# A change to a kernel

A Trainium2 kernel in Tile. Each change is traced through the code before it is run; then its result is given, and at the end why.

## The inputs

From the reference program:

~~~python
kernel_name = 'mk_decoder_preln_d1_seqx_r8_d90bc3'
~~~

The reference program's inputs, by name, type and shape:

~~~text
x: float32 [64, 64, 128]
ctx_1024: float32 [64, 64, 128]
L0_attn_W_DQ: float32 [128, 32]
L0_attn_b_DQ: float32 [32]
L0_attn_W_UQ: float32 [32, 1024]
L0_attn_b_UQ: float32 [1024]
L0_attn_W_DKV: float32 [128, 32]
L0_attn_b_DKV: float32 [32]
L0_attn_W_UK: float32 [32, 1024]
L0_attn_b_UK: float32 [1024]
L0_attn_W_UV: float32 [32, 1024]
L0_attn_b_UV: float32 [1024]
L0_attn_W_QR: float32 [32, 256]
L0_attn_b_QR: float32 [256]
L0_attn_W_KR: float32 [128, 32]
L0_attn_b_KR: float32 [32]
L0_attn_W_O: float32 [1024, 128]
L0_attn_b_O: float32 [128]
L0_xattn_Wg: float32 [128, 8]
L0_xattn_bg: float32 [8]
L0_xattn_W1: float32 [8, 128, 512]
L0_xattn_b1: float32 [8, 512]
L0_xattn_W2: float32 [8, 512, 128]
L0_xattn_b2: float32 [8, 128]
L0_ffn_gate_w: float32 [32, 128]
L0_ffn_gate_bias: float32 [32]
L0_ffn_w_gate: float32 [32, 64, 128]
L0_ffn_w_up: float32 [32, 64, 128]
L0_ffn_w_down: float32 [32, 128, 64]
L0_ffn_sh_gate: float32 [128, 128]
L0_ffn_sh_up: float32 [128, 128]
L0_ffn_sh_down: float32 [128, 128]
~~~

## The kernel

This version passes the check below.

~~~python
import math
from contextlib import ExitStack
import concourse.bass as bass
import concourse.tile as tile
from concourse import mybir
from concourse.masks import make_identity
from concourse._compat import with_exitstack
F32 = mybir.dt.float32
F32R = mybir.dt.float32r
BF16 = mybir.dt.bfloat16
I32 = mybir.dt.int32
U32 = mybir.dt.uint32
DRAM = bass.MemoryType.DRAM
AF = mybir.ActivationFunctionType
ALU = mybir.AluOpType
AX = mybir.AxisListType
PSUM = bass.MemoryType.PSUM
P = 128
D = 128
B, S = 64, 64
TOK = B * S
TB = 512
NBLK = TOK // TB
NB = TB // S
NT = TB // P
NTT = TOK // P
H = 8
NQ = H // 2
DC = 32
DK = DC + 1
KA = DC + 2 * DK
HG = 3
NG = (H + HG - 1) // HG
EX = 8
TOPK = 2
XT = 512
XC = XT // P
NX = (TOPK * TOK + EX * (XT - 1)) // XT
FC = 4
ER = 32
NCH = ER // 2
GR = 8
EPS = 1e-5
NEVER = -3.0e38
@with_exitstack
def decoder_kernel(ctx: ExitStack, tc: tile.TileContext, a: dict, out: bass.AP):
    nc = tc.nc
    wp = ctx.enter_context(tc.tile_pool(name="weights", bufs=1))
    sm = ctx.enter_context(tc.tile_pool(name="small", bufs=1))
    dram = ctx.enter_context(tc.tile_pool(name="dram", bufs=1, space=DRAM))
    def load(pool, name, shape, src=None, eng=None):
        t = pool.tile(shape, F32, tag=name, name=name)
        (eng or nc.sync).dma_start(out=t, in_=a[name] if src is None else src)
        return t
    def in_tiles(ap, blk):
        return ap[blk * TB : (blk + 1) * TB, :].rearrange("(n p) d -> p n d", p=P)
    xs = wp.tile([P, NTT, D], F32, tag="xs", name="xs")
    def xblk(blk):
        return xs[:, blk * NT : (blk + 1) * NT, :]
    nc.sync.dma_start(out=xblk(0), in_=in_tiles(a["x"], 0))
    ident = wp.tile([P, P], F32, tag="ident", name="ident")
    make_identity(nc, ident)
    neg_half = wp.tile([P, NT], F32, tag="neg_half", name="neg_half")
    nc.gpsimd.memset(neg_half, -0.5)
    def per_row(ap, shape):
        return ap.unsqueeze(ap.ndim).to_broadcast(shape)
    def pair(pool, name, shape):
        return [pool.tile(shape, F32R, tag=name + x, name=name + x) for x in "hl"]
    def split(hi, lo, src, hi_eng=None, lo_eng=None):
        if hi_eng is nc.vector:
            nc.vector.tensor_copy(hi, src)
        else:
            nc.scalar.copy(hi, src)
        (lo_eng or nc.vector).tensor_tensor(lo, src, hi, ALU.subtract)
    def mm3(out, w, x, start, stop):
        nc.tensor.matmul(out, lhsT=w[0], rhs=x[0], start=start, stop=False)
        nc.tensor.matmul(out, lhsT=w[0], rhs=x[1], start=False, stop=False)
        nc.tensor.matmul(out, lhsT=w[1], rhs=x[0], start=False, stop=stop)
    def moments(x):
        nt = x.shape[1]
        stats = sm.tile([P, NT, 6], F32, tag="stats", name="stats", bufs=2)
        mv = sm.tile([P, NT, 2], F32, tag="mv", name="mv", bufs=3)
        for n in range(nt):
            nc.vector.bn_stats(stats[:, n, :], x[:, n, :])
            nc.vector.bn_aggr(mv[:, n, :], stats[:, n, :])
        ve = sm.tile([P, NT], F32, tag="ve", name="ve", bufs=2)
        nc.vector.tensor_scalar(ve[:, 0:nt], mv[:, 0:nt, 1], EPS, None, ALU.add)
        rstd = sm.tile([P, NT], F32, tag="rstd", name="rstd", bufs=3)
        nc.gpsimd.tensor_tensor(rstd[:, 0:nt], ve[:, 0:nt], neg_half[:, 0:nt], ALU.pow)
        return mv, rstd
    def scaled(x, mv, rstd, pool, tag, bufs):
        xn = pool.tile([P, x.shape[1], D], F32, tag=tag, name=tag, bufs=bufs)
        for n in range(x.shape[1]):
            nc.vector.tensor_scalar(xn[:, n, :], x[:, n, :], mv[:, n, 0:1], rstd[:, n : n + 1], ALU.subtract, ALU.mult)
        return xn
    def scaled_act(x, mv, rstd, pool, tag, bufs):
        n = x.shape[1]
        off = sm.tile([P, NT], F32, tag="off", name="off", bufs=2)
        nc.vector.scalar_tensor_tensor(off[:, 0:n], mv[:, 0:n, 0], -1.0, rstd[:, 0:n], ALU.mult, ALU.mult)
        xn = pool.tile([P, n, D], F32, tag=tag, name=tag, bufs=bufs)
        for i in range(n):
            nc.scalar.activation(
                xn[:, i, :], x[:, i, :], AF.Identity, bias=off[:, i : i + 1], scale=rstd[:, i : i + 1]
            )
        return xn
    def transposed(src, ps, tag, cols=NT):
        pt = ps.tile([D, cols * P], F32, tag=tag, name="pt")
        for n in range(cols):
            nc.tensor.transpose(pt[:, n * P : (n + 1) * P], src[:, n, :], ident)
        return pt
    def transposed_back(yT, ps, tag, cols=NT):
        pt = ps.tile([P, cols, D], F32, tag=tag, name="pt")
        for n in range(cols):
            nc.tensor.transpose(pt[:, n, :], yT[:, n * P : (n + 1) * P], ident)
        return pt
    def drain(g):
        for _ in g:
            pass
    def together(main, n_main, side, n_side):
        done = 0
        for i, _ in enumerate(main):
            while side is not None and done < (i + 1) * n_side / n_main:
                if next(side, "end") == "end":
                    side = None
                done += 1
        if side is not None:
            drain(side)
    slots = dram.tile([NX * XT, D], F32, tag="slots", name="slots")
    results = dram.tile([NX * XT, D], F32, tag="results", name="results")
    xw = dram.tile([EX, P, 4, FC * P], F32, tag="xw", name="xw")
    slot = [wp.tile([P, NTT], U32, tag=f"slot{k}", name=f"slot{k}") for k in range(TOPK)]
    weight = [wp.tile([P, NTT], F32, tag=f"weight{k}", name=f"weight{k}") for k in range(TOPK)]
    expert = wp.tile([P, NX], I32, tag="expert", name="expert")
    tri = wp.tile([P, EX * EX], F32, tag="tri", name="tri")
    ctx_a = ExitStack()
    wa = ctx_a.enter_context(tc.tile_pool(name="attn_w", bufs=1))
    aa = ctx_a.enter_context(tc.tile_pool(name="attn_a", bufs=2))
    ps = ctx_a.enter_context(tc.tile_pool(name="ps_attn", bufs=2, space=PSUM))
    rt = ctx_a.enter_context(tc.tile_pool(name="route", bufs=1))
    ctx_p = ExitStack()
    prep = ctx_p.enter_context(tc.tile_pool(name="prep", bufs=1))
    w_in = load(wa, "w_in", [P, KA + P + 3])
    w_cq, w_z = w_in[:, 0:KA], w_in[:, KA : KA + P]
    b_cq, b_z, b_v = (w_in[:, KA + P + i : KA + P + i + 1] for i in range(3))
    w_qk = load(prep, "w_qk", [P, H * (KA + DC + 1)])
    w_uq = w_qk[:, 0 : H * KA].rearrange("p (h c) -> p h c", c=KA)
    w_uk = w_qk[:, H * KA : H * (KA + DC)].rearrange("p (h c) -> p h c", c=DC)
    b_uk = w_qk[:, H * (KA + DC) :]
    m = prep.tile([P, H, KA], F32, tag="m_f", name="m_f")
    for r in (DC, 3 * DC):
        nc.sync.dma_start(out=m[r : r + DC], in_=a["w_qr"])
    nc.sync.dma_start(out=xblk(1), in_=in_tiles(a["x"], 1))
    own = load(prep, "own", [HG * DK, HG])
    w_vo = load(prep, "w_vo", [P, H * (S + D + 1)])
    w_uv = w_vo[:, 0 : H * S].rearrange("p (h c) -> p h c", c=S)
    w_o = w_vo[:, H * S : H * (S + D)].rearrange("p (h c) -> p h c", c=D)
    b_uv = w_vo[:, H * (S + D) :]
    b_o = load(prep, "b_o", [1, D])
    m_hl = pair(wa, "m", [P, H, DK])
    ms_hl = pair(prep, "ms", [P, H, KA])
    vo = wa.tile([S + 1, NQ, D], F32, tag="vo", name="vo")
    b_k = wa.tile([HG * DK, NG], F32, tag="b_k", name="b_k")
    bs_k = prep.tile([KA, H], F32, tag="bs_k", name="bs_k")
    def groups():
        return [(g, HG * g, min(HG, H - HG * g)) for g in range(NG)]
    def prepare_keys():
        for i in range(2):
            hs = slice(i * H // 2, (i + 1) * H // 2)
            pm = ps.tile([DC, H // 2, KA], F32, tag="a", name="pm")
            for h in range(H // 2):
                g = i * H // 2 + h
                nc.tensor.matmul(pm[:, h, :], lhsT=w_uk[:, g, :], rhs=w_uq[:, g, :], start=True, stop=True)
            nc.vector.tensor_copy(m[0:DC, hs], pm)
            nc.scalar.copy(m[2 * DC : 3 * DC, hs], pm)
        split(*ms_hl, m)
        pb = ps.tile([KA, H], F32, tag="d", name="pbs")
        for h in range(H):
            nc.tensor.matmul(pb[:, h : h + 1], lhsT=w_uq[:, h, :], rhs=b_uk[:, h : h + 1], start=True, stop=True)
        nc.vector.tensor_copy(bs_k, pb)
    def prepare_more_keys():
        once = slice(DC, DC + DK)
        for t, ts in zip(m_hl, ms_hl):
            nc.gpsimd.tensor_copy(t, ts[:, :, once])
        w1q = prep.tile([P, H, DK], F32, tag="w1q", name="w1q")
        nc.gpsimd.tensor_copy(w1q, w_uq[:, :, once])
        pb = ps.tile([HG * DK, NG, HG], F32, tag="d", name="pb")
        for g, h, n in groups():
            nc.tensor.matmul(
                pb[0 : n * DK, g, 0:n], lhsT=w1q[:, h : h + n, :].rearrange("p h c -> p (h c)"),
                rhs=b_uk[:, h : h + n], start=True, stop=True,
            )
        for g, h, n in groups():
            t = prep.tile([HG * DK, HG], F32, tag="b_own", name="b_own", bufs=NG)
            nc.vector.tensor_tensor(t[0 : n * DK, 0:n], pb[0 : n * DK, g, 0:n], own[0 : n * DK, 0:n], ALU.mult)
            nc.vector.tensor_reduce(b_k[0 : n * DK, g : g + 1], t[0 : n * DK, 0:n], AX.X, ALU.add)
    def prepare_values():
        pv = ps.tile([S, NQ, D], F32, tag="a", name="pv")
        for q in range(NQ):
            for j in range(2):
                h = 2 * q + j
                nc.tensor.matmul(pv[:, q, :], lhsT=w_uv[:, h, :], rhs=w_o[:, h, :], start=j == 0, stop=j == 1)
        nc.scalar.copy(vo[0:S], pv)
        pb = ps.tile([1, D], F32, tag="d", name="pbx")
        for h in range(H):
            nc.tensor.matmul(pb, lhsT=b_uv[:, h : h + 1], rhs=w_o[:, h, :], start=h == 0, stop=False)
        for q in range(NQ):
            nc.tensor.matmul(pb, lhsT=b_v[0:S], rhs=vo[0:S, q, :], start=False, stop=q == NQ - 1)
        nc.vector.tensor_tensor(vo[S : S + 1, 0, :], pb, b_o, ALU.add)
    UB = 2
    units = [[0], [1]] + [[b, b + 1] for b in range(2, NBLK, UB)]
    cq2, zb2 = [], []
    kz2 = [wa.tile([KA, H, UB * NB, S], F32R, tag="kz0", name="kz0")]
    for k in range(2):
        cq2.append(wa.tile([KA, UB * NB, 2, S], F32R, tag=f"cq{k}", name=f"cq{k}"))
        zb2.append(wa.tile([P, UB * NB, 2, DC], F32, tag=f"zb{k}", name=f"zb{k}"))
    def blank(k, eng):
        eng.memset(cq2[k].bitcast(F32)[:, :, 1, :], 0.0)
        eng.memset(zb2[k], 0.0)
    az3 = [wa.tile([S + 1, NQ, P], F32, tag=f"az{k}", name=f"az{k}") for k in range(3)]
    def place(blk):
        return (0 if blk < 2 else blk // UB % 2), blk % UB * NB
    def keys(unit):
        n = len(unit)
        k, s0 = place(unit[0])
        cq, zb = cq2[k], zb2[k]
        xT = aa.tile([D, UB, TB], F32, tag="xT", name="xT", bufs=1)
        z = aa.tile([P, UB, TB], F32R, tag="z", name="z", bufs=1)
        for i, blk in enumerate(unit):
            x = xblk(blk)
            mv, rstd = moments(x)
            yield
            xn = scaled_act(x, mv, rstd, aa, "xn", 1)
            pt = transposed(xn, ps, "a")
            nc.scalar.copy(xT[:, i], pt)
            yield
            seqs = slice(s0 + i * NB, s0 + (i + 1) * NB)
            pq = ps.tile([KA, NB, S], F32, tag="a", name="pq")
            nc.tensor.matmul(pq.rearrange("p b t -> p (b t)"), lhsT=w_cq, rhs=xT[:, i], start=True, stop=True)
            nc.scalar.activation(cq[:, seqs, 0, :], pq, AF.Identity, bias=b_cq[0:KA])
            nc.vector.scalar_tensor_tensor(
                cq[0:DC, seqs, 0, :], pq[0:DC], b_cq[0:DC], cq[0:DC, seqs, 0, :], ALU.add, ALU.subtract
            )
            pz = ps.tile([P, TB], F32, tag="a", name="pz")
            nc.tensor.matmul(pz, lhsT=w_z, rhs=xT[:, i], start=True, stop=True)
            nc.scalar.activation(z[:, i], pz, AF.Identity, bias=b_z)
            nc.vector.scalar_tensor_tensor(z[S:P, i], pz[S:P], b_z[S:P], z[S:P, i], ALU.add, ALU.subtract)
            yield
            pv = ps.tile([P, NT, DC], F32, tag="d", name="pv")
            for t in range(NT):
                nc.tensor.matmul(
                    pv[:, t, :], lhsT=xT[:, i, t * P : (t + 1) * P], rhs=w_z[:, 0:DC], start=True, stop=True
                )
            for o in range(2):
                for j in range(2):
                    nc.scalar.copy(
                        zb[j * S : (j + 1) * S, s0 + i * NB + o : s0 + (i + 1) * NB : 2, j, :], pv[o * S : (o + 1) * S]
                    )
            yield
        if n == 1:
            kz = kz2[k]
            for h in range(H):
                pk = ps.tile([KA, NB, S], F32, tag="a", name="pks")
                o = pk.rearrange("p b t -> p (b t)")
                nc.tensor.matmul(o, lhsT=ms_hl[0][:, h, :], rhs=z[:, 0], start=True, stop=False)
                nc.tensor.matmul(o, lhsT=ms_hl[1][0:S, h, :], rhs=z[0:S, 0], start=False, stop=True)
                t = kz[:, h, s0 : s0 + NB, :]
                nc.scalar.activation(t, pk, AF.Identity, bias=bs_k[:, h : h + 1])
                r = slice(2 * DC, KA - 1)
                nc.vector.scalar_tensor_tensor(t[r], pk[r], bs_k[r, h : h + 1], t[r], ALU.add, ALU.subtract)
                if h % 2:
                    yield
            return
        kz = kz2[k]
        for g, h0, hn in groups():
            rows = hn * DK
            kk = [aa.tile([HG * DK, UB, TB], F32R, tag=f"kk{x}", name=f"kk{x}", bufs=3) for x in "hl"]
            for i in range(n):
                pk = ps.tile([HG * DK, TB], F32, tag="a", name="pk")
                w = [t[:, h0 : h0 + hn, :].rearrange("p h c -> p (h c)") for t in m_hl]
                nc.tensor.matmul(pk[0:rows], lhsT=w[0], rhs=z[:, i], start=True, stop=False)
                nc.tensor.matmul(pk[0:rows], lhsT=w[1][0:S], rhs=z[0:S, i], start=False, stop=True)
                b = b_k[0:rows, g : g + 1]
                nc.scalar.activation(kk[0][0:rows, i], pk[0:rows], AF.Identity, bias=b)
                nc.vector.scalar_tensor_tensor(
                    kk[1][0:rows, i], pk[0:rows], b, kk[0][0:rows, i], ALU.add, ALU.subtract
                )
                if i < n - 1:
                    yield
            seqs = slice(s0, s0 + n * NB)
            for j in range(hn):
                for r0, width, src in ((0, DC, kk[0]), (DC, DK, kk[0]), (DC + DK, DK, kk[1])):
                    nc.sync.dma_start(
                        out=kz[r0 : r0 + width, h0 + j, seqs, :].rearrange("c b t -> c (b t)").bitcast(F32),
                        in_=src[j * DK : j * DK + width, 0:n].rearrange("c i t -> c (i t)").bitcast(F32),
                    )
            yield
    scale = 1.0 / math.sqrt(D + DC)
    prs, ats, atTs, x_mv, xns = {}, {}, {}, {}, {}
    def scores(t):
        k, s0 = place(t // NT)
        s0 += t % NT * 2
        prs[t] = ps.tile([P, H, S], F32, tag="b", name="pr")
        for i in range(2):
            nc.tensor.matmul(
                prs[t], lhsT=cq2[k].rearrange("p b k t -> p (b k t)")[:, (2 * s0 + i) * S : (2 * s0 + i + 2) * S],
                rhs=kz2[k][:, :, s0 + i, :], start=i == 0, stop=i == 1,
            )
    def relative(t):
        shape = [P, H, S]
        pr = prs.pop(t)
        mx = sm.tile([P, H], F32, tag="amx", name="amx", bufs=2)
        nc.vector.tensor_reduce(mx, pr, AX.X, ALU.max)
        ats[t] = aa.tile(shape, F32, tag="at", name="at", bufs=4)
        nc.vector.tensor_tensor(ats[t], pr, per_row(mx, shape), ALU.subtract)
    def exponent(t):
        nc.scalar.activation(ats[t], ats[t], AF.Exp, scale=scale)
    def weighted(t):
        den = sm.tile([P, H], F32, tag="aden", name="aden", bufs=2)
        nc.vector.tensor_reduce(den, ats[t], AX.X, ALU.add)
        nc.vector.reciprocal(den, den)
        nc.gpsimd.tensor_tensor(ats[t], ats[t], per_row(den, [P, H, S]), ALU.mult)
    def turned(t):
        pt = ps.tile([P, NQ, P], F32, tag="c", name="pt_at")
        at = ats.pop(t)
        for q in range(NQ):
            nc.tensor.transpose(pt[:, q, :], at[:, 2 * q : 2 * q + 2, :].rearrange("p h t -> p (h t)"), ident)
        atTs[t] = aa.tile([P, NQ, P], F32, tag="atT", name="atT")
        nc.scalar.copy(atTs[t], pt)
    def values(t):
        k, s0 = place(t // NT)
        s0 += t % NT * 2
        pu = ps.tile([S, NQ, P], F32, tag="c", name="pu")
        atT = atTs.pop(t)
        for i in range(2):
            r = slice(i * S, (i + 1) * S)
            nc.tensor.matmul(
                pu[:, :, r], lhsT=zb2[k][:, s0 + i].rearrange("p j c -> p (j c)"), rhs=atT[:, :, r],
                start=True, stop=True,
            )
        nc.scalar.copy(az3[t % 3][0:S], pu)
    def added(t):
        az = az3[t % 3]
        po = ps.tile([P, D], F32, tag="d", name="po")
        for q in range(NQ):
            r = slice(0, S + 1 if q == 0 else S)
            nc.tensor.matmul(po, lhsT=az[r, q, :], rhs=vo[r, q, :], start=q == 0, stop=q == NQ - 1)
        nc.vector.tensor_tensor(xs[:, t, :], po, xs[:, t, :], ALU.add)
    sent = []
    def send(t):
        last = t >= NTT - NT
        xn = xns[t if last else t // NT * NT]
        for k in range(TOPK):
            i = nc.gpsimd.indirect_dma_start(
                out=slots[:, :], out_offset=bass.IndirectOffsetOnAxis(ap=slot[k][:, t : t + 1], axis=0),
                in_=xn[:, 0 if last else t % NT, :], in_offset=None,
            )
            for j in sent:
                tc.declare_no_dep(i.ins, j.ins, reason="every slot is written once")
            sent.append(i)
    def routing():
        wg = load(rt, "wg", [D, EX])
        bg = load(rt, "bg", [P, EX], a["bg"].partition_broadcast(P))
        nc.sync.dma_start(out=tri, in_=a["tri"].partition_broadcast(P))
        tri_b = rt.tile([P, P], BF16, tag="tri_b", name="tri_b")
        ones_b = rt.tile([P, P], BF16, tag="ones_b", name="ones_b")
        nc.gpsimd.memset(ones_b, 1.0)
        nc.gpsimd.memset(tri_b, 1.0)
        nc.gpsimd.affine_select(
            out=tri_b, in_=tri_b, compare_op=ALU.is_gt, fill=0.0, base=0, pattern=[[1, P]], channel_multiplier=-1
        )
        count = rt.tile([P, 32], F32, tag="count", name="count")
        nc.gpsimd.iota(count, [[1, 32]], channel_multiplier=0, allow_small_or_imprecise_dtypes=True)
        zero = rt.tile([P, D], F32, tag="zero", name="zero")
        nc.gpsimd.memset(zero, 0.0)
        shape = [P, NTT, EX]
        lg = rt.tile(shape, F32, tag="lg", name="lg")
        for blk in range(NBLK):
            cx = rt.tile([D, TB], F32, tag="ctx", name="ctx", bufs=3)
            nc.sync.dma_start(out=cx, in_=a["ctxT"][:, blk * TB : (blk + 1) * TB])
            pl = ps.tile([P, NT, EX], F32, tag="d", name="pl")
            for n in range(NT):
                nc.tensor.matmul(pl[:, n, :], lhsT=cx[:, n * P : (n + 1) * P], rhs=wg, start=True, stop=True)
            s = slice(blk * NT, (blk + 1) * NT)
            nc.vector.tensor_tensor(lg[:, s], pl, bg.unsqueeze(1).to_broadcast([P, NT, EX]), ALU.add)
            yield
        for i in range(NX):
            nc.sync.dma_start(
                out=slots[i * XT : (i + 1) * XT, :].rearrange("(p r) d -> p r d", p=P),
                in_=zero.unsqueeze(1).to_broadcast([P, XC, D]),
            )
        top = rt.tile(shape, F32, tag="top8", name="top8")
        idx = rt.tile(shape, U32, tag="idx8", name="idx8")
        for n in range(NTT):
            nc.vector.max(top[:, n, :], lg[:, n, :])
            nc.vector.max_index(idx[:, n, :], top[:, n, :], lg[:, n, :])
            if n % 8 == 7:
                yield
        ex = rt.tile([P, NTT], F32, tag="ex", name="ex")
        nc.vector.tensor_tensor(ex, top[:, :, 1], top[:, :, 0], ALU.subtract)
        nc.scalar.activation(ex, ex, AF.Exp)
        nc.vector.tensor_scalar(weight[0], ex, 1.0, None, ALU.add)
        nc.vector.reciprocal(weight[0], weight[0])
        nc.vector.tensor_tensor(weight[1], ex, weight[0], ALU.mult)
        best = rt.tile([P, TOPK, NTT], F32, tag="best2", name="best2")
        one = [rt.tile(shape, F32, tag=f"one{k}", name=f"one{k}") for k in range(TOPK)]
        numbers = count[:, 0:EX].unsqueeze(1).to_broadcast(shape)
        for k in range(TOPK):
            nc.vector.tensor_copy(best[:, k, :], idx[:, :, k])
            nc.vector.tensor_tensor(one[k], numbers, per_row(best[:, k, :], shape), ALU.is_equal)
        mask = rt.tile(shape, BF16, tag="mask", name="mask")
        nc.vector.tensor_tensor(mask, one[0], one[1], ALU.add)
        yield
        pp = ps.tile(shape, F32, tag="d", name="pp")
        nc.tensor.matmul(
            pp.rearrange("p n e -> p (n e)"), lhsT=tri_b, rhs=mask.rearrange("p n e -> p (n e)"),
            start=True, stop=False,
        )
        for s in range(1, NTT):
            nc.tensor.matmul(
                pp[:, s:].rearrange("p n e -> p (n e)"), lhsT=ones_b,
                rhs=mask[:, 0 : NTT - s].rearrange("p n e -> p (n e)"), start=False, stop=s == NTT - 1,
            )
        mine = rt.tile([P, EX], F32, tag="mine", name="mine")
        nc.vector.tensor_reduce(mine, mask.rearrange("p n e -> p e n"), AX.X, ALU.add)
        mine_b = rt.tile([P, EX], BF16, tag="mine_b", name="mine_b")
        nc.vector.tensor_copy(mine_b, mine)
        pn = ps.tile([P, EX], F32, tag="d", name="pn")
        nc.tensor.matmul(pn, lhsT=ones_b, rhs=mine_b, start=True, stop=True)
        yield
        square = [P, EX, EX]
        full = rt.tile([P, EX], F32, tag="full", name="full")
        nc.vector.tensor_scalar(full, count[:, 0:EX], float(XT), None, ALU.mult)
        t8 = rt.tile(square, F32, tag="t8", name="t8")
        tiles = rt.tile([P, EX], F32, tag="tiles", name="tiles")
        nc.vector.tensor_copy(tiles, pn)
        nc.vector.tensor_tensor(t8, per_row(tiles, square), full.unsqueeze(1).to_broadcast(square), ALU.is_gt)
        nc.vector.tensor_reduce(tiles, t8, AX.X, ALU.add)
        base = rt.tile([P, EX], F32, tag="base", name="base")
        nc.vector.tensor_tensor(
            t8, tri.rearrange("p (e j) -> p e j", j=EX), tiles.unsqueeze(1).to_broadcast(square), ALU.mult
        )
        nc.vector.tensor_reduce(base, t8, AX.X, ALU.add)
        nc.vector.tensor_tensor(tiles, tiles, base, ALU.add)
        past = rt.tile([P, NX, EX], F32, tag="past", name="past")
        nc.vector.tensor_tensor(
            past, per_row(count[:, 0:NX], [P, NX, EX]), tiles.unsqueeze(1).to_broadcast([P, NX, EX]), ALU.is_ge
        )
        ef = rt.tile([P, NX], F32, tag="ef", name="ef")
        nc.vector.tensor_reduce(ef, past, AX.X, ALU.add)
        nc.vector.tensor_scalar(expert, ef, float(EX - 1), None, ALU.min)
        nc.vector.tensor_scalar(base, base, float(XT), None, ALU.mult)
        pos = rt.tile(shape, F32, tag="pos", name="pos")
        nc.vector.tensor_tensor(pos, pp, base.unsqueeze(1).to_broadcast(shape), ALU.add)
        yield
        for k in range(TOPK):
            nc.vector.tensor_tensor(one[k], one[k], pos, ALU.mult)
            nc.vector.tensor_reduce(best[:, k, :], one[k], AX.X, ALU.add)
            nc.vector.tensor_copy(slot[k], best[:, k, :])
        yield
    def expert_weights():
        for e in range(EX):
            for k in range(2):
                st = stg.tile([P, FC * P], F32, tag="st", name="st", bufs=2)
                if k == 0:
                    nc.sync.dma_start(out=st, in_=a["w1"][e])
                else:
                    nc.sync.dma_start(
                        out=st.rearrange("p (c d) -> p c d", d=D), in_=a["w2"][e].rearrange("(c p) d -> p c d", p=P)
                    )
                w = stg.tile([P, 2, FC * P], F32R, tag="wsp", name="wsp", bufs=2)
                split(w[:, 0], w[:, 1], st)
                nc.sync.dma_start(out=xw[e, :, 2 * k : 2 * k + 2, :], in_=w.bitcast(F32))
                yield
    idle = prep.tile([P, TB], BF16, tag="idle", name="idle")
    nc.vector.memset(idle, 0.0)
    warm = ps.tile([P, TB], F32, tag="b", name="warm")
    for i in range(12):
        nc.tensor.matmul(warm, lhsT=idle[:, 0:P], rhs=idle, start=True, stop=True)
    blank(0, nc.vector)
    first = keys(units[0])
    for i in range(2):
        next(first)
    prepare_keys()
    drain(first)
    blank(1, nc.gpsimd)
    for k in range(3):
        nc.gpsimd.memset(az3[k][S : S + 1, 0, :], 1.0)
    scores(0)
    route = routing()
    next(route)
    prepare_values()
    nc.sync.dma_start(
        out=xs[:, 2 * NT :, :], in_=a["x"][2 * TB :, :].rearrange("(n p) d -> p n d", p=P)
    )
    experts = expert_weights()
    todo = []
    routed = False
    side, unit = None, 1
    lag = 6
    nkeys = {1: 4 + H // 2, UB: (4 + NG) * UB}
    for t in range(NTT + lag):
        blk = t // NT
        if t == NT:
            prepare_more_keys()
            ctx_p.close()
            stg = ctx_a.enter_context(tc.tile_pool(name="staged", bufs=1))
            kz2.append(stg.tile([KA, H, UB * NB, S], F32R, tag="kz1", name="kz1"))
        if side is None and unit < len(units) and t >= units[unit - 1][0] * NT + (2 if unit > 2 else 0):
            side = keys(units[unit])
            left = NT * len(units[unit - 1])
            per = nkeys[len(units[unit])] / (left * (0.8 if unit == 1 else 0.4))
            done = want = 0
            unit += 1
        def some(part):
            nonlocal side, done, want
            if side is None:
                return
            want += per * part
            while done < want and side is not None:
                done += 1
                if next(side, "end") == "end":
                    side = None
        if 0 <= t - 1 < NTT:
            weighted(t - 1)
        if t < NTT:
            relative(t)
        if 0 <= t - 2 < NTT:
            turned(t - 2)
        some(0.34)
        if t < NTT:
            exponent(t)
        if 0 <= t - 3 < NTT:
            values(t - 3)
        some(0.33)
        if 0 <= t - 4 < NTT:
            added(t - 4)
            b, i = (t - 4) // NT, (t - 4) % NT
            if b == NBLK - 1:
                x = xs[:, t - 4 : t - 3, :]
                x_mv[t - 4] = moments(x)
            elif i == NT - 1:
                x_mv[b * NT] = moments(xblk(b))
        if t - 5 in x_mv or (t - 5) - NT + 1 in x_mv:
            i = min(x_mv)
            n = 1 if i >= NTT - NT else NT
            xns[i] = scaled(xs[:, i : i + n, :], *x_mv.pop(i), aa, "xo", 5)
            todo += range(i, i + n)
        if t + 1 < NTT:
            if t % NT == NT - 1 and side is not None and units[unit - 1][0] <= blk + 1:
                drain(side)
                side = None
            scores(t + 1)
        some(0.33)
        if not routed:
            routed = next(route, "end") == "end"
            if t < NT:
                routed = routed or next(route, "end") == "end"
                routed = routed or next(route, "end") == "end"
        else:
            if t > NT:
                next(experts, None)
            for _ in range(2 if len(todo) > 2 * NT else 1):
                if todo:
                    send(todo.pop(0))
    drain(experts)
    for t in todo:
        send(t)
    ctx_a.close()
    wf = ctx.enter_context(tc.tile_pool(name="ffn_w", bufs=1))
    f_gate, f_up = (pair(wf, n, [D, NCH + 1, P]) for n in ("f_gate", "f_up"))
    f_down = pair(wf, "f_down", [P, NCH + 1, D])
    gate_w = pair(wf, "gate_w", [D, ER])
    gate_b = load(wf, "gate_b", [P, ER], a["gate_b"].partition_broadcast(P))
    ctx_x = ExitStack()
    xa = ctx_x.enter_context(tc.tile_pool(name="expert_a", bufs=2))
    ps = ctx_x.enter_context(tc.tile_pool(name="ps_expert", bufs=2, space=PSUM))
    def ffn_weights():
        def one(pr, at, src):
            st = xa.tile([P, 512], F32, tag="st", name="st")
            if src.ndim == 2:
                v = st[:, 0 : src.shape[-1]]
            else:
                v = st[:, 0 : src.shape[-1] * src.shape[-2]].rearrange("p (c d) -> p c d", d=src.shape[-1])
            nc.sync.dma_start(out=v, in_=src)
            split(at(pr[0]), at(pr[1]), v)
        one(gate_w, lambda t: t, a["gate_w"])
        yield
        for k in [NCH, *range(0, NCH, 4)]:
            s = slice(k, k + (1 if k == NCH else 4))
            for pr, n in ((f_gate, "f_gate"), (f_up, "f_up"), (f_down, "f_down")):
                one(pr, lambda t: t[:, s, :], a[n][:, s, :])
                yield
    def fetch(i):
        e = nc.sync.value_load(expert[0:1, i : i + 1], min_val=0, max_val=EX - 1)
        w = xa.tile([P, 4, FC * P], F32R, tag="w", name="w", bufs=3)
        nc.sync.dma_start(out=w.bitcast(F32), in_=xw[bass.ds(e, 1)].rearrange("o p k f -> (o p) k f"))
        b = xa.tile([P, FC + 1], F32, tag="b", name="b", bufs=3)
        nc.sync.dma_start(out=b, in_=a["b12"][bass.ds(e, 1)].rearrange("o p k -> (o p) k"))
        x = xa.tile([P, XC, D], F32, tag="x", name="x", bufs=3)
        nc.sync.dma_start(out=x, in_=slots[i * XT : (i + 1) * XT, :].rearrange("(p c) d -> p c d", c=XC))
        return w, b, x
    def expert_tiles():
        fetched = {i: fetch(i) for i in range(2)}
        xTs = {}
        def turn(i):
            pt = transposed(fetched[i][2], ps, "t", XC)
            xTs[i] = [xa.tile([D, XT], F32R, tag=f"xT{k}", name=f"xT{k}") for k in "hl"]
            split(*xTs[i], pt)
        turn(0)
        hs, pys = {}, {}
        def finish(i):
            yT = xa.tile([D, XT], F32, tag="yT", name="yT")
            nc.scalar.activation(yT, pys.pop(i), AF.Identity, bias=fetched[i][1][:, FC : FC + 1])
            return yT
        def store(i, yT):
            pt = transposed_back(yT, ps, "t", XC)
            y = xa.tile([P, XC, D], F32, tag="y", name="y")
            nc.scalar.copy(y, pt)
            nc.sync.dma_start(out=results[i * XT : (i + 1) * XT, :].rearrange("(p c) d -> p c d", c=XC), in_=y)
        def up(i, f):
            w, b, _ = fetched[i]
            ph = ps.tile([P, XT], F32, tag="ph", name="ph", bufs=3)
            s = slice(f * P, (f + 1) * P)
            mm3(ph, (w[:, 0, s], w[:, 1, s]), xTs[i], True, True)
            h = xa.tile([P, XT], F32, tag="h", name="h", bufs=3)
            nc.scalar.activation(h, ph, AF.Relu, bias=b[:, f : f + 1])
            hs[i, f] = [xa.tile([P, XT], F32R, tag=f"h{k}", name=f"h{k}", bufs=4) for k in "hl"]
            split(*hs[i, f], h, hi_eng=nc.vector if f % 2 else None)
        def down(i, f):
            if f == 0:
                pys[i] = ps.tile([D, XT], F32, tag="py", name="py")
            w = fetched[i][0]
            s = slice(f * P, (f + 1) * P)
            mm3(pys[i], (w[:, 2, s], w[:, 3, s]), hs.pop((i, f)), f == 0, f == FC - 1)
        steps = [(i, f) for i in range(NX) for f in range(FC)]
        lag = 2
        y = {}
        for k in range(len(steps) + lag + 3):
            if k < len(steps):
                i, f = steps[k]
                if f == 0 and i + 2 < NX:
                    fetched[i + 2] = fetch(i + 2)
                up(i, f)
                if f == 1 and i + 1 < NX:
                    turn(i + 1)
            if 0 <= k - lag < len(steps):
                i, f = steps[k - lag]
                down(i, f)
                if f == FC - 1:
                    y[i] = finish(i)
            if k - lag - 2 >= 0 and (k - lag - 2) % FC == FC - 1 and (k - lag - 2) // FC < NX:
                i = (k - lag - 2) // FC
                store(i, y.pop(i))
                fetched.pop(i)
            yield
    together(expert_tiles(), NX * FC, ffn_weights(), 18)
    ctx_x.close()
    fa = ctx.enter_context(tc.tile_pool(name="ffn_a", bufs=2))
    ps = ctx.enter_context(tc.tile_pool(name="ps_ffn", bufs=1, space=PSUM))
    gathered = {}
    def gather(blk):
        g = [fa.tile([P, NT, D], F32, tag=f"g{k}", name=f"g{k}") for k in range(TOPK)]
        gathered[blk] = g
        for n in range(NT):
            t = blk * NT + n
            for k in range(TOPK):
                nc.gpsimd.indirect_dma_start(
                    out=g[k][:, n, :], out_offset=None, in_=results[:, :],
                    in_offset=bass.IndirectOffsetOnAxis(ap=slot[k][:, t : t + 1], axis=0),
                )
            yield
    def routed_weights(xT):
        pl = ps.tile([P, NT, ER], F32, tag="t", name="pl")
        for n in range(NT):
            mm3(pl[:, n, :], [t[:, n * P : (n + 1) * P] for t in xT], gate_w, True, True)
        shape = [P, NT, ER]
        groups = [P, NT * GR, 4]
        scores = sm.tile(shape, F32, tag="scores", name="scores")
        nc.scalar.activation(scores, pl, AF.Sigmoid)
        yield
        sc = sm.tile(shape, F32, tag="sc", name="sc")
        nc.vector.tensor_tensor(sc, scores, gate_b.unsqueeze(1).to_broadcast(shape), ALU.add)
        g4 = sc.rearrange("p n (g k) -> p (n g) k", k=4)
        pairs = sm.tile([P, NT * GR, 6], F32, tag="pairs", name="pairs")
        nc.vector.tensor_tensor(pairs[:, :, 0:3], g4[:, :, 0:3], g4[:, :, 1:4], ALU.add)
        nc.vector.tensor_tensor(pairs[:, :, 3:5], g4[:, :, 0:2], g4[:, :, 2:4], ALU.add)
        nc.vector.tensor_tensor(pairs[:, :, 5:6], g4[:, :, 0:1], g4[:, :, 3:4], ALU.add)
        best = sm.tile([P, NT, GR], F32, tag="best", name="best")
        nc.vector.tensor_reduce(best.rearrange("p n g -> p (n g)"), pairs, AX.X, ALU.max)
        yield
        chosen = sm.tile([P, NT, GR], F32, tag="chosen", name="chosen")
        top4 = sm.tile([P, NT, GR], F32, tag="top4", name="top4")
        for n in range(NT):
            nc.vector.max(top4[:, n, :], best[:, n, :])
        nc.vector.memset(top4[:, :, 4:GR], NEVER)
        for n in range(NT):
            nc.vector.match_replace(chosen[:, n, :], top4[:, n, :], best[:, n, :], NEVER)
        nc.vector.tensor_tensor(chosen, chosen, best, ALU.not_equal)
        masked = sm.tile(shape, F32, tag="masked", name="masked")
        nc.vector.tensor_tensor(
            masked.rearrange("p n (g k) -> p (n g) k", k=4), g4,
            per_row(chosen.rearrange("p n g -> p (n g)"), groups), ALU.mult,
        )
        nc.vector.tensor_scalar(masked, masked, 0.0, None, ALU.add)
        yield
        left = sm.tile(shape, F32, tag="left", name="left")
        for n in range(NT):
            top = sm.tile([P, 8], F32, tag="top", name="top", bufs=4)
            nc.vector.max(top, masked[:, n, :])
            nc.vector.match_replace(left[:, n, :], top, masked[:, n, :], NEVER)
        c = sm.tile(shape, F32, tag="c32", name="c32")
        nc.vector.tensor_tensor(c, left, masked, ALU.not_equal)
        nc.vector.tensor_tensor(c, c, scores, ALU.mult)
        den = sm.tile([P, NT], F32, tag="den", name="den")
        nc.vector.tensor_reduce(den, c, AX.X, ALU.add)
        nc.vector.tensor_scalar(den, den, 1e-20, 0.4, ALU.add, ALU.mult)
        nc.vector.reciprocal(den, den)
        nc.vector.tensor_tensor(c, c, per_row(den, shape), ALU.mult)
        yield
        pt = ps.tile([ER, TB], F32, tag="t", name="pt")
        for n in range(NT):
            nc.tensor.transpose(pt[:, n * P : (n + 1) * P], c[:, n, :], ident)
        cT = fa.tile([ER, TB], F32, tag="c32T", name="c32T")
        nc.scalar.copy(cT, pt)
        d = dram.tile([ER, TB], F32, tag="c32d", name="c32d", bufs=2)
        nc.sync.dma_start(out=d, in_=cT)
        yield d
    ready = {}
    def begin(blk):
        x = xblk(blk)
        g = gathered.pop(blk)
        xT = [fa.tile([D, TB], F32R, tag=f"xT{k}", name=f"xT{k}") for k in "hl"]
        ready[blk] = [xT, None]
        pt = ps.tile([D, TB], F32, tag="t", name="pt")
        for n in range(NT):
            t = blk * NT + n
            for k in range(TOPK):
                nc.vector.scalar_tensor_tensor(
                    x[:, n, :], g[k][:, n, :], weight[k][:, t : t + 1], x[:, n, :], ALU.mult, ALU.add
                )
            mv, rstd = moments(x[:, n : n + 1, :])
            xn = scaled_act(x[:, n : n + 1, :], mv, rstd, fa, "xn", 4)
            s = slice(n * P, (n + 1) * P)
            nc.tensor.transpose(pt[:, s], xn[:, 0, :], ident)
            split(xT[0][:, s], xT[1][:, s], pt[:, s])
            if n % 2:
                yield
        for d in routed_weights(xT):
            ready[blk][1] = d
            yield
    def routed_experts(blk):
        x = xblk(blk)
        acc = ps.tile([D, TB], F32, tag="acc", name="acc")
        order = [NCH, *range(NCH)]
        hs, cs = {}, [None]
        xT, cd = ready[blk]
        def up(k):
            if k < NCH:
                if k % 2 == 0:
                    cs[0] = fa.tile([P, 2, TB], F32, tag="c", name="c")
                    rows = cd.rearrange("(k j) t -> j k t", j=2)
                    for j in range(2):
                        nc.sync.dma_start(
                            out=cs[0][j * 64 : (j + 1) * 64], in_=rows[j, k : k + 2, :].partition_broadcast(64)
                        )
                c = cs[0][:, k % 2, :]
            pg = ps.tile([P, TB], F32, tag="ps", name="pg", bufs=5)
            mm3(pg, (f_gate[0][:, k, :], f_gate[1][:, k, :]), xT, True, True)
            pu = ps.tile([P, TB], F32, tag="ps", name="pu", bufs=5)
            mm3(pu, (f_up[0][:, k, :], f_up[1][:, k, :]), xT, True, True)
            g = fa.tile([P, TB], F32, tag="g", name="g", bufs=3)
            nc.scalar.activation(g, pg, AF.Silu)
            gu = fa.tile([P, TB], F32, tag="gu", name="gu", bufs=6)
            nc.vector.tensor_tensor(gu, g, pu, ALU.mult)
            if k < NCH:
                nc.gpsimd.tensor_tensor(gu, gu, c, ALU.mult)
            hs[k] = [fa.tile([P, TB], F32R, tag=f"h{i}", name=f"h{i}", bufs=3) for i in "hl"]
            split(*hs[k], gu)
        def down(k):
            mm3(acc, (f_down[0][:, k, :], f_down[1][:, k, :]), hs.pop(k), k == order[0], k == order[-1])
        lag = 2
        for j in range(len(order) + lag):
            if j < len(order):
                up(order[j])
            if j >= lag:
                down(order[j - lag])
            yield
        yT = fa.tile([D, TB], F32, tag="yT", name="yT", bufs=1)
        nc.scalar.copy(yT, acc)
        yield
        pt = transposed_back(yT, ps, "t2")
        nc.vector.tensor_tensor(x, pt, x, ALU.add)
        nc.sync.dma_start(out=in_tiles(out, blk), in_=x)
        yield
    def next_block(blk):
        yield from begin(blk)
        if blk + 1 < NBLK:
            yield from gather(blk + 1)
    ctx.enter_context(tc.manual_schedule(engines={mybir.EngineType.Pool}))
    drain(gather(0))
    drain(begin(0))
    drain(gather(1))
    for blk in range(NBLK):
        together(routed_experts(blk), 18, next_block(blk + 1) if blk + 1 < NBLK else None, 24)
def laid_out(i):
    import numpy as np
    g = {k: np.asarray(v) for k, v in i.items()}
    f = np.float32
    def c(v):
        return np.ascontiguousarray(v)
    at, xa, ff = "L0_attn_", "L0_xattn_", "L0_ffn_"
    stack = [*range(DC), *range(DK), *range(DK)]
    def heads(w, b, width):
        return np.concatenate([w, b[None]], 0).reshape(DK, H, width).transpose(2, 1, 0)[:, :, stack]
    def flat(v):
        return v.reshape(P, -1)
    def column(v):
        return np.concatenate([v, np.zeros(P - len(v), f)])[:, None]
    def per_head(w):
        return w.reshape(DC, H, D).transpose(2, 1, 0)
    w_uv = np.zeros((D, NQ, 2, 2, DC), f)
    for j in range(2):
        w_uv[:, :, j, j, :] = per_head(g[at + "W_UV"])[:, j::2, :]
    z_w = np.concatenate([g[at + "W_DKV"], g[at + "W_KR"]], 1)
    z_b = np.concatenate([g[at + "b_DKV"], g[at + "b_KR"]])
    b_dq, one = g[at + "b_DQ"], np.ones(1, f)
    def columns(routed, shared):
        m = np.concatenate([routed.reshape(ER * 64, D), shared], 0)
        return c(m.reshape(NCH + 1, P, D).transpose(2, 0, 1))
    down = np.concatenate(
        [g[ff + "w_down"].transpose(0, 2, 1).reshape(ER * 64, D), g[ff + "sh_down"].T], 0
    )
    return {
        "x": g["x"].reshape(TOK, D),
        "ctxT": c(g["ctx_1024"].reshape(TOK, D).T),
        "w_in": c(np.concatenate([
            g[at + "W_DQ"], g[at + "W_DQ"], np.zeros((D, 1), f), g[at + "W_DQ"], np.zeros((D, 1), f), z_w, z_w,
            column(np.concatenate([b_dq, b_dq, one, b_dq, one])), column(np.concatenate([z_b, z_b])),
            column(np.concatenate([g[at + "b_DKV"]] * 2)),
        ], 1)),
        "w_qk": c(np.concatenate([
            flat(heads(g[at + "W_UQ"], g[at + "b_UQ"], D)), flat(per_head(g[at + "W_UK"])), g[at + "b_UK"].reshape(H, D).T
        ], 1)),
        "w_qr": c(heads(g[at + "W_QR"], g[at + "b_QR"], DC)),
        "own": c(np.repeat(np.eye(HG, dtype=f), DK, 0)),
        "w_vo": c(np.concatenate([
            flat(w_uv), flat(g[at + "W_O"].reshape(H, D, D).transpose(1, 0, 2)), g[at + "b_UV"].reshape(H, D).T
        ], 1)),
        "b_o": g[at + "b_O"][None],
        "wg": g[xa + "Wg"],
        "bg": g[xa + "bg"],
        "tri": c(np.tril(np.ones((8, 8), f), -1).reshape(-1)),
        "b12": c(np.concatenate([g[xa + "b1"].reshape(EX, FC, P), g[xa + "b2"][:, None]], 1).transpose(0, 2, 1)),
        "w1": g[xa + "W1"],
        "w2": g[xa + "W2"],
        "gate_w": c(g[ff + "gate_w"].T),
        "gate_b": g[ff + "gate_bias"],
        "f_gate": columns(g[ff + "w_gate"], g[ff + "sh_gate"]),
        "f_up": columns(g[ff + "w_up"], g[ff + "sh_up"]),
        "f_down": c(down.reshape(NCH + 1, P, D).transpose(1, 0, 2)),
    }
def kernel(**inputs):
    import concourse.bacc as bacc
    from concourse.bass_utils import run_bass_kernel_spmd
    nc = bacc.Bacc("TRN2", target_bir_lowering=False, num_devices=1)
    arrays, aps = {}, {}
    for name, v in laid_out(inputs).items():
        arrays[f"in_{name}"] = v
        aps[name] = nc.dram_tensor(f"in_{name}", v.shape, mybir.dt.from_np(v.dtype), kind="ExternalInput").ap()
    out = nc.dram_tensor("out_x", (TOK, D), F32, kind="ExternalOutput").ap()
    with tile.TileContext(nc, schedule_with_timeline_sim=True) as tc:
        decoder_kernel(tc, aps, out)
    r = run_bass_kernel_spmd(nc, [arrays], core_ids=[0])
    return r.results[0]["out_x"].reshape(B, S, D)
~~~

## The check

Each version is built for the chip and then run in the instruction-level simulator with its race detector on. The run must end, and the outputs must be finite and agree with the reference within bounds. A version can fail by a data race, a semaphore race, a deadlock, NaN or inf, wrong values, a read of memory that it has not written, or a refusal by the build. The simulator fills memory that was never written with NaN and refuses most reads of bytes that still belong to an earlier tile. Tile gives a tile its slot at its first write; tiles of one tag take their slots in the order in which the code first writes them, while other ready work may be reordered; a deadlock over slots is found when the kernel is built.

## Change 1, to the kernel above

~~~diff
--- before.py
+++ after.py
@@ -658,17 +658,14 @@
     fa = ctx.enter_context(tc.tile_pool(name="ffn_a", bufs=2))
     ps = ctx.enter_context(tc.tile_pool(name="ps_ffn", bufs=1, space=PSUM))
     gathered = {}
-    def gather(blk):
-        g = [fa.tile([P, NT, D], F32, tag=f"g{k}", name=f"g{k}") for k in range(TOPK)]
-        gathered[blk] = g
-        for n in range(NT):
-            t = blk * NT + n
-            for k in range(TOPK):
-                nc.gpsimd.indirect_dma_start(
-                    out=g[k][:, n, :], out_offset=None, in_=results[:, :],
-                    in_offset=bass.IndirectOffsetOnAxis(ap=slot[k][:, t : t + 1], axis=0),
-                )
-            yield
+    def gather(blk, n, k):
+        if n == 0 and k == 0:
+            gathered[blk] = [fa.tile([P, NT, D], F32, tag=f"g{k}", name=f"g{k}") for k in range(TOPK)]
+        t = blk * NT + n
+        nc.gpsimd.indirect_dma_start(
+            out=gathered[blk][k][:, n, :], out_offset=None, in_=results[:, :],
+            in_offset=bass.IndirectOffsetOnAxis(ap=slot[k][:, t : t + 1], axis=0),
+        )
     def routed_weights(xT):
         pl = ps.tile([P, NT, ER], F32, tag="t", name="pl")
         for n in range(NT):
@@ -725,83 +722,143 @@
         d = dram.tile([ER, TB], F32, tag="c32d", name="c32d", bufs=2)
         nc.sync.dma_start(out=d, in_=cT)
         yield d
-    ready = {}
-    def begin(blk):
+    order = [NCH, *range(NCH)]
+    CH = len(order)
+    xTs, pts, cds, cs, pgu, gus, hs, accs, lns = {}, {}, {}, {}, {}, {}, {}, {}, {}
+    def summed(blk, n):
+        t = blk * NT + n
+        x = xs[:, t, :]
+        for k in range(TOPK):
+            nc.vector.scalar_tensor_tensor(
+                x, gathered[blk][k][:, n, :], weight[k][:, t : t + 1], x, ALU.mult, ALU.add
+            )
+        lns[t] = moments(xs[:, t : t + 1, :])
+    def normalised(blk, n):
+        t = blk * NT + n
+        lns[t] = scaled_act(xs[:, t : t + 1, :], *lns.pop(t), fa, "xn", 3)
+    def turned(blk, n):
+        if n == 0:
+            xTs[blk] = [fa.tile([D, TB], F32R, tag=f"xT{k}", name=f"xT{k}") for k in "hl"]
+            pts[blk] = ps.tile([D, TB], F32, tag="t", name="pt")
+        s = slice(n * P, (n + 1) * P)
+        nc.tensor.transpose(pts[blk][:, s], lns.pop(blk * NT + n)[:, 0, :], ident)
+        nc.scalar.copy(xTs[blk][0][:, s], pts[blk][:, s])
+    def rest(blk, n):
+        s = slice(n * P, (n + 1) * P)
+        nc.vector.tensor_tensor(xTs[blk][1][:, s], pts[blk][:, s], xTs[blk][0][:, s], ALU.subtract)
+    def start(blk):
+        for n in range(NT + 3):
+            for i, part in enumerate((summed, normalised, turned, rest)):
+                if 0 <= n - i < NT:
+                    part(blk, n - i)
+            yield
+        for cds[blk] in routed_weights(xTs[blk]):
+            yield
+    def up(q):
+        blk, k = q // CH, order[q % CH]
+        pgu[q] = [ps.tile([P, TB], F32, tag="ps", name=n, bufs=5) for n in ("pg", "pu")]
+        for p, w in zip(pgu[q], (f_gate, f_up)):
+            mm3(p, (w[0][:, k, :], w[1][:, k, :]), xTs[blk], True, True)
+    def gate(q):
+        gus[q] = fa.tile([P, TB], F32, tag="g", name="g", bufs=GB)
+        nc.scalar.activation(gus[q], pgu[q][0], AF.Silu)
+    def gated(q):
+        nc.vector.tensor_tensor(gus[q], gus[q], pgu.pop(q)[1], ALU.mult)
+    def combine(blk, i):
+        cs[blk, i] = fa.tile([P, 2, TB], F32, tag="c", name="c", bufs=3)
+        rows = cds[blk].rearrange("(k j) t -> j k t", j=2)
+        for j in range(2):
+            nc.sync.dma_start(
+                out=cs[blk, i][j * 64 : (j + 1) * 64], in_=rows[j, 2 * i : 2 * i + 2, :].partition_broadcast(64)
+            )
+    def weighted(q):
+        blk, k = q // CH, order[q % CH]
+        if k < NCH:
+            nc.gpsimd.tensor_tensor(gus[q], gus[q], cs[blk, k // 2][:, k % 2, :], ALU.mult)
+    def high(q):
+        hs[q] = [fa.tile([P, TB], F32R, tag=f"h{i}", name=f"h{i}", bufs=7) for i in "hl"]
+        nc.scalar.copy(hs[q][0], gus[q])
+    def low(q):
+        nc.vector.tensor_tensor(hs[q][1], gus.pop(q), hs[q][0], ALU.subtract)
+    def down(q):
+        blk, k = q // CH, order[q % CH]
+        if q % CH == 0:
+            accs[blk] = ps.tile([D, TB], F32, tag="acc", name="acc")
+        mm3(accs[blk], (f_down[0][:, k, :], f_down[1][:, k, :]), hs.pop(q), q % CH == 0, q % CH == CH - 1)
+    def end(blk):
+        yT = fa.tile([D, TB], F32, tag="yT", name="yT", bufs=1)
+        nc.scalar.copy(yT, accs.pop(blk))
+        yield
         x = xblk(blk)
-        g = gathered.pop(blk)
-        xT = [fa.tile([D, TB], F32R, tag=f"xT{k}", name=f"xT{k}") for k in "hl"]
-        ready[blk] = [xT, None]
-        pt = ps.tile([D, TB], F32, tag="t", name="pt")
-        for n in range(NT):
-            t = blk * NT + n
-            for k in range(TOPK):
-                nc.vector.scalar_tensor_tensor(
-                    x[:, n, :], g[k][:, n, :], weight[k][:, t : t + 1], x[:, n, :], ALU.mult, ALU.add
-                )
-            mv, rstd = moments(x[:, n : n + 1, :])
-            xn = scaled_act(x[:, n : n + 1, :], mv, rstd, fa, "xn", 4)
-            s = slice(n * P, (n + 1) * P)
-            nc.tensor.transpose(pt[:, s], xn[:, 0, :], ident)
-            split(xT[0][:, s], xT[1][:, s], pt[:, s])
-            if n % 2:
-                yield
-        for d in routed_weights(xT):
-            ready[blk][1] = d
-            yield
-    def routed_experts(blk):
-        x = xblk(blk)
-        acc = ps.tile([D, TB], F32, tag="acc", name="acc")
-        order = [NCH, *range(NCH)]
-        hs, cs = {}, [None]
-        xT, cd = ready[blk]
-        def up(k):
-            if k < NCH:
-                if k % 2 == 0:
-                    cs[0] = fa.tile([P, 2, TB], F32, tag="c", name="c")
-                    rows = cd.rearrange("(k j) t -> j k t", j=2)
-                    for j in range(2):
-                        nc.sync.dma_start(
-                            out=cs[0][j * 64 : (j + 1) * 64], in_=rows[j, k : k + 2, :].partition_broadcast(64)
-                        )
-                c = cs[0][:, k % 2, :]
-            pg = ps.tile([P, TB], F32, tag="ps", name="pg", bufs=5)
-            mm3(pg, (f_gate[0][:, k, :], f_gate[1][:, k, :]), xT, True, True)
-            pu = ps.tile([P, TB], F32, tag="ps", name="pu", bufs=5)
-            mm3(pu, (f_up[0][:, k, :], f_up[1][:, k, :]), xT, True, True)
-            g = fa.tile([P, TB], F32, tag="g", name="g", bufs=3)
-            nc.scalar.activation(g, pg, AF.Silu)
-            gu = fa.tile([P, TB], F32, tag="gu", name="gu", bufs=6)
-            nc.vector.tensor_tensor(gu, g, pu, ALU.mult)
-            if k < NCH:
-                nc.gpsimd.tensor_tensor(gu, gu, c, ALU.mult)
-            hs[k] = [fa.tile([P, TB], F32R, tag=f"h{i}", name=f"h{i}", bufs=3) for i in "hl"]
-            split(*hs[k], gu)
-        def down(k):
-            mm3(acc, (f_down[0][:, k, :], f_down[1][:, k, :]), hs.pop(k), k == order[0], k == order[-1])
-        lag = 2
-        for j in range(len(order) + lag):
-            if j < len(order):
-                up(order[j])
-            if j >= lag:
-                down(order[j - lag])
-            yield
-        yT = fa.tile([D, TB], F32, tag="yT", name="yT", bufs=1)
-        nc.scalar.copy(yT, acc)
-        yield
         pt = transposed_back(yT, ps, "t2")
         nc.vector.tensor_tensor(x, pt, x, ALU.add)
         nc.sync.dma_start(out=in_tiles(out, blk), in_=x)
         yield
-    def next_block(blk):
-        yield from begin(blk)
-        if blk + 1 < NBLK:
-            yield from gather(blk + 1)
-    ctx.enter_context(tc.manual_schedule(engines={mybir.EngineType.Pool}))
-    drain(gather(0))
-    drain(begin(0))
-    drain(gather(1))
-    for blk in range(NBLK):
-        together(routed_experts(blk), 18, next_block(blk + 1) if blk + 1 < NBLK else None, 24)
+    HOLD, RATE, START1, GB = 9, 0.6, 3, 10
+    def weigh_at(q):
+        if 0 < q < CH:
+            return max(q + 1, HOLD + int((q - 1) * RATE))
+        return q + 1
+    ctx.enter_context(tc.manual_schedule(engines={
+        mybir.EngineType.PE, mybir.EngineType.DVE, mybir.EngineType.Activation, mybir.EngineType.Pool
+    }))
+    for n in range(3):
+        for k in range(TOPK):
+            gather(0, n, k)
+    first = start(0)
+    next(first)
+    for k in range(TOPK):
+        gather(0, 3, k)
+    for n in range(NT + 2):
+        next(first)
+    for n in range(NT):
+        for k in range(TOPK):
+            gather(1, n, k)
+    NQC = NBLK * CH
+    at = {}
+    for q in range(NQC):
+        w = weigh_at(q)
+        for i, part in enumerate((weighted, high, low, down)):
+            at.setdefault(w + i, {}).setdefault(part, []).append(q)
+        if order[q % CH] < NCH and order[q % CH] % 2 == 0:
+            c = w - 5 if q >= CH else max(w - 5, HOLD - 1)
+            if q >= 7:
+                c = max(c, weigh_at(q - 5))
+            at.setdefault(c, {}).setdefault(combine, []).append(q)
+    starts, ends = [first], []
+    for s in range(NQC + 6):
+        now = at.get(s, {})
+        for b in range(1, NBLK):
+            if s == (START1 if b == 1 else (b - 1) * CH):
+                starts.append(start(b))
+        for q in now.get(high, ()):
+            high(q)
+        if s < NQC:
+            up(s)
+            gate(s)
+        if 0 <= s - 1 < NQC:
+            gated(s - 1)
+        for q in now.get(weighted, ()):
+            weighted(q)
+        b, i = s // CH + 2, s % CH - 4
+        if b < NBLK and 0 <= i < NT * TOPK:
+            gather(b, i // TOPK, i % TOPK)
+        for q in now.get(low, ()):
+            low(q)
+        for q in now.get(down, ()):
+            down(q)
+            if q % CH == CH - 1:
+                ends.append(end(q // CH))
+        for g in list(starts):
+            if next(g, "end") == "end":
+                starts.remove(g)
+        for g in list(ends):
+            if next(g, "end") == "end":
+                ends.remove(g)
+        for q in now.get(combine, ()):
+            combine(q // CH, order[q % CH] // 2)
+    for g in ends:
+        drain(g)
 def laid_out(i):
     import numpy as np
     g = {k: np.asarray(v) for k, v in i.items()}
~~~

### Trace

1. Hunks in order.
   - `gather(blk, n, k)` now issues one indirect DMA. Tags `g0`/`g1` (2 slots each) are made at n=0, k=0.
   - `begin`/`routed_experts` are split into `summed`, `normalised`, `turned`, `rest`, `start`, `up`, `gate`, `gated`, `combine`, `weighted`, `high`, `low`, `down`, `end`. Tag `xn` goes 4→3, `c` 2→3, `hh`/`hl` 3→7; `gu` is merged into `g`, now 10. PSUM tags stay `t` 1, `t2` 1, `acc` 1, `ps` 5.
   - `manual_schedule` now covers PE, DVE, Activation and Pool, where it covered Pool alone.
   - The driver is a step loop `for s in range(NQC + 6)`, with NQC = 8*17 = 136, and a table `at` built from `weigh_at`.

2. Space. PSUM: 1+1+1+5 = 8 banks, all eight, as before. SBUF `fa` per partition: g0/g1 8 KiB, xT pair 8, xn 1.5, g 20, c 12, h pair 28, yT 2, c32T 4, about 84 KiB. `ffn_w` is six 8704-byte tiles, about 51 KiB, and `xs` is 16 KiB. With small tiles the sum is near 160 KiB, far below the roughly 208 KiB the Trainium skill's SBUF page gives as usable. Closed.

3. Gathers. Are block tiles filled before `summed` reads them? Block 0: n=0..2 are issued before `next(first)` and n=3 before the call that runs `summed(0, 3)`. Block 1 is gathered before the loop and read at s=3..6. Block 2: `b, i = s // CH + 2, s % CH - 4` gives s=4..11, with `start(2)` beginning at s=17. Its g slots are those of block 0, whose reads are done. The comprehension's `k` does not disturb the argument `k`. Closed.

4. `weigh_at`. q=0 gives 1. For q=1..16, max(q+1, 9+int((q-1)*0.6)): q=1,2→9; 3,4→10; 5→11; 6,7→12; 8,9→13; 10→14; 11,12→15; 13,14→16; 15→17; 16→9+int(9.0)=18 (q+1 is 17). q=17→18, q=18→19, then q+1. High is at w+1, low at w+2, down at w+3.

5. Tag `g`, 10 slots. `gate(11)` at s=11 needs the tile of q=1, whose last reader `low(1)` is written later in the same step. Is that a cycle? `gate(11)` is on ACT, `low(1)` on DVE. Before `low(1)` on DVE stands `gated(10)`, which needs `gate(10)` and `up(10)`, both from s=10; `high(1)` was on ACT at s=10. Nothing before `low(1)` needs an ACT instruction after `gate(11)`. No cycle. `gate(12)` needs `low(2)` at s=11, `gate(16)` needs `low(6)` at s=14; later ones have more room. Closed.

6. Tags `hh`/`hl`, 7 slots. Live at a `high` are the tiles of three consecutive w values, at most five (w=12,13,14: q=6..10). The order is by q. `ps`: at `up(s)` the last `pu` is still held; 2+1 (plus a `pg` being read) fits 5. Closed.

7. Tag `c`, 3 slots. q=1,3,5 are fetched at s=8, q=7 at s=9 after `weighted(2)` at s=9, q=9 at s=10 after `weighted(4)`. q=18: c = max(14, weigh_at(13)=16) = 16. `cds[0]` is set at s=4 (the fifth yield of `routed_weights`), `cds[1]` at s=14 (12 calls from s=3). Both precede their `combine`. Block b≥2: d at 17(b-1)+11, combine at 17b-3. Closed.

8. Tag `t`, 1 slot, and xT, 2 slots. `start(0)` ends its use of `t` with the `cT` copy at s=4; `pts[1]` is first written at s=5. `start(2)` takes xT at s=19; block 0's last `up` is s=16. Closed.

9. Tag `acc`, 1 slot: `accs[blk] = ps.tile([D, TB], F32, tag="acc", name="acc")` in a pool with `bufs=1`. When does block 1 first write it, against block 0's evacuation? By step 4, w(16) = w(17) = 18, so `down(16)` and `down(17)` are both in step 21. The loop `for q in now.get(down, ()):` runs `down(16)`, appends `end(0)` to `ends`, then runs `down(17)`, whose first matmul needs the `acc` slot. That slot is freed only by `nc.scalar.copy(yT, accs.pop(blk))` of `end(0)`, written later in the step, in the `ends` loop.

10. A later reader is not in itself a cycle (step 5), so what stands between? After the downs and before `ends` comes `for g in list(starts):`. `start(2)` was appended at s=17 (b=2, (2-1)*17), so s=21 is its fifth call, n=4. It runs `normalised(2, 3)` on ACT, then `turned(2, 2)`: `nc.tensor.transpose(pts[blk][:, s], ...)` on PE and `nc.scalar.copy(xTs[blk][0][:, s], pts[blk][:, s])` on ACT, then `rest(2, 1)`.
    - PE order: `down(16)`, `down(17)`, transpose of `turned(2, 2)`.
    - ACT order: `high`, `gate(21)`, `normalised(2, 3)`, copy of `turned(2, 2)`, yT copy of `end(0)`.
    - `down(17)` waits for the yT copy; the yT copy sits behind the `turned` copy; that copy waits for its transpose; the transpose sits behind `down(17)`.
    The loop closes. PE and Activation are both in the `manual_schedule` set, whose name and purpose put their instructions in written order, so neither the transpose nor the yT copy may be moved forward.

11. Could another boundary escape or worsen this? For b≥1, q=17b+16 has down at q+4 and the next block's first down at q+5, so the yT copy is written a step earlier and is ready. Only the block 0 to block 1 boundary puts both downs in one step, because RATE makes q=16 as late as q=17.

12. Remaining places. `t2` is used by `end` only, one block at a time. For `d`, block 2's write at s=28 comes after block 0's last combine. Arithmetic matches the old chain: silu, times pu, times c, split, three matmuls. `weighted` on Pool touches SBUF only, so the rule that GpSimd cannot access PSUM holds.

13. Weighing. Values, space, uninitialised reads and engine legality all close. The one fault is the wait cycle of steps 9 and 10 over the single `acc` slot, independent of timing provided the manual schedule keeps written order. The forecast is a deadlock, expected to be reported when the slots are assigned during the build.

Verdict before the run: it deadlocks (chance of passing: 10 in 100).

### Result

The version deadlocked.

~~~text
DeadlockException: Deadlock detected!
Tile acc_5425 (needed by I-5426, InstMatmult from kernel.py::76) is waiting for a slot of tag 'acc' (without tag= or offset=, a tile's tag is its name) of pool 'ps_ffn' (bufs=1); all of that tag's slots are held by acc_4832.
Tile c_5470 (needed by I-5471, InstDMACopy from kernel.py::771) is waiting for a slot of tag 'c' (without tag= or offset=, a tile's tag is its name) of pool 'ffn_a' (bufs=3); all of that tag's slots are held by c_5274, c_5314, c_5398.
If the tiles on a line above must be live at the same time, raise bufs= for their tag or give some of them another tag.
  line 928, in kernel: with tile.TileContext(nc, schedule_with_timeline_sim=True) as tc:
~~~

## Trying a fix

Steps 9 and 10 found this: acc_5425 is block 1's accumulator, wanted by `down(17)`; acc_4832 is block 0's. The c_5470 line likely follows from the stalled queues. The yT copy must be written before `down(17)`; PSUM has no bank for a second `acc`.

~~~diff
--- before.py
+++ after.py
@@ -850,4 +850,5 @@
             if q % CH == CH - 1:
                 ends.append(end(q // CH))
+                next(ends[-1])
         for g in list(starts):
             if next(g, "end") == "end":
~~~

The yT copy now precedes `down(17)` and the `turned(2, 2)` copy in written order, and needs only `down(16)`, so `acc` is freed without anything behind `down(17)`. The `ends` loop then writes the `t2` transposes and the add in the same step; `t2` is free and their inputs stand earlier. No tile or byte is added. The remaining risk is a later fault that this stall hid. Chance of passing: 88 in 100.

The patched version passed the check.

The run bears out the cycle, and the patch cures it for the check; it was not run on a chip. "The yT copy must be written before `down(17)`" is too strong: by step 5's reasoning, writing it after `down(17)` but ahead of the `starts` loop would likely serve, and changing `RATE` is another place. All eight blocks now run both `end` stages in one step, giving up the step between `yT` copy and `t2` transposes.

## Why change 1 failed

A slot changes hands only once the old tile's last reader has run, and no engine held to written order may place that reader behind work that waits for the new tile. That a tile takes its slot at its first write comes from the check; that `manual_schedule` keeps written order is inferred from the code and the runs. The original finished each block's `routed_experts`, yT copy included, before the next block's first `down`, and pinned only Pool.

On a chip. The build stops while the instructions are being ordered, so no program exists and nothing reaches a chip.

The trace in hindsight. The forecast was right, and steps 9 and 10 decided it. Step 10 rested on an inference, that `manual_schedule` keeps "written order"; the failure and the patched version both fit it. The trace did not foresee the second waiting tile, `c_5470`; the fetch steps of step 7 hold, and that wait likely follows from the stalled engines. Step 11, that only the block 0 to block 1 boundary fails, agrees with the numbers of step 4; the patched version does not test it alone, since it moves the yT copy at every boundary.

To carry over. When a software pipeline pins several engines to written order, check each tag wherever a new tile takes over an old tile's slot, and a tag with one slot at every block boundary: the release of the old tile must be written before the new tile's first write, or must not wait, on its own engine or through another, for anything that waits behind that write.
